# A change to a kernel

A Trainium2 kernel in raw Bass. Each change is traced through the code before it is run; then its result is given, and at the end why.

## The inputs

From the reference program:

~~~python
kernel_name = 'mk_adaln_d1_jaxref_r8_7c14a1'
~~~

The reference program's inputs, by name, type and shape:

~~~text
L0_attn_x: float32 [8, 512, 128]
L0_attn_A: float32 [64, 64]
L0_attn_Bw: float32 [64, 128]
L0_attn_Bb: float32 [64]
L0_attn_Cw: float32 [128, 64]
L0_attn_Cb: float32 [128]
L0_attn_Dw: float32 [128, 128]
L0_attn_Db: float32 [128]
L0_attn_W_ih: float32 [384, 128]
L0_attn_b_ih: float32 [384]
L0_attn_W_hh: float32 [384, 128]
L0_attn_b_hh: float32 [384]
L0_attn_proj_w: float32 [128, 128]
L0_attn_proj_b: float32 [128]
L0_attn_gate_w: float32 [2, 128]
L0_attn_gate_b: float32 [2]
L0_ffn_gate_w: float32 [8, 128]
L0_ffn_w1: float32 [8, 128, 512]
L0_ffn_b1: float32 [8, 512]
L0_ffn_w2: float32 [8, 512, 128]
L0_ffn_b2: float32 [8, 128]
L0_c: float32 [8, 128]
L0_wmod: float32 [128, 768]
~~~

## The kernel

This version passes the check below.

~~~python
import concourse.bass as bass
from concourse import mybir
from contextlib import ExitStack
F32 = mybir.dt.float32
BF16 = mybir.dt.bfloat16
ALU = mybir.AluOpType
ACT = mybir.ActivationFunctionType
AX = mybir.AxisListType
P = 128
B = 8
T = 16
NT = 32
SSM = 64
E = 8
FC = 4
EPS = 1e-5
ZS_COLS = 2 * B
BANK = 512
WIDE = 96
KB = 3
W_HH, W_IH, W_B, W_DG = 0, 3 * P, 6 * P, 7 * P
W_PROJ = W_DG + P + 2
W_ROUTE = W_PROJ + P
W_MOD = W_ROUTE + E
W_ALL = W_MOD + 6 * P
BI_OUT = 0
BI_B2 = BI_OUT + 2 * P + 2
BI_ALL = BI_B2 + E * P
CB_IN, CB_HN, CB_IH, CB_HH = 0, 1, 2, 5
CB_ALL = 8
C_ID, C_SCORE = 0, P
C_ALL = C_SCORE + E
Y_S, Y_G, Y_R = 0, P, P + 2
FFN0 = 12
SEED_STEPS = 4
BIAS_STEPS = 9
LOOP_FIRST, LOOP_TURNS = 4, 13
def adaln_kernel(nc, x, silu_in, weights, ssm_weights, w1, b1, w2, col_bias, bias_a, bias_b,
                 bias_const, const, out):
    ctx = ExitStack()
    with ctx:
        def sb(name, shape, dt=F32):
            return ctx.enter_context(nc.sbuf_tensor(name, shape, dt))
        def bank(name):
            return ctx.enter_context(nc.psum_tensor(name, [P, 512], F32))
        def sem(name):
            return ctx.enter_context(nc.semaphore(name))
        x_sb = sb("x_sb", [P, NT * P])
        w_sb = sb("w_sb", [P, W_ALL])
        ws_sb = sb("ws_sb", [SSM, SSM + P])
        w1_sb = sb("w1_sb", [P, E * FC * P])
        w2_sb = sb("w2_sb", [P, E * FC * P])
        b1_sb = sb("b1_sb", [P, E * FC])
        cb_sb = sb("cb_sb", [P, CB_ALL])
        gate_bias = sb("gate_bias", [P, 3])
        r_seed = sb("r_seed", [P, P])
        zs_seed = sb("zs_seed", [P, T * ZS_COLS])
        const_sb = sb("const_sb", [P, C_ALL])
        ba_sb = sb("ba_sb", [KB, BI_ALL])
        bb_sb = sb("bb_sb", [KB, BI_ALL])
        bc_sb = sb("bc_sb", [KB, KB])
        part_f = sb("part_f", [KB, BI_ALL])
        part_b = sb("part_b", [KB, BI_ALL], BF16)
        bias_bf = sb("bias_bf", [KB, BI_ALL], BF16)
        ones_bf = sb("ones_bf", [KB, P], BF16)
        ct_sb = sb("ct_sb", [P, B])
        ct_sig = sb("ct_sig", [P, B])
        ct_tok = sb("ct_tok", [P, P])
        mod = sb("mod", [P, 6 * P])
        mod_a = sb("mod_a", [P, 2 * P])
        mod_s = sb("mod_s", [P, 2 * P])
        h_hist = sb("h_hist", [P, 2, P + WIDE - B])
        zeros = sb("zeros", [P, P])
        s_hist = sb("s_hist", [SSM, 2, P])
        in_sb = sb("in_sb", [P, 2, P])
        sigr_sb = sb("sigr_sb", [P, 2, B])
        sig_sb = sb("sig_sb", [P, 2, ZS_COLS])
        a1_sb = sb("a1_sb", [P, 2, B])
        a2_sb = sb("a2_sb", [P, 2, B])
        zh_sb = sb("zh_sb", [P, 2, B])
        n_sb = sb("n_sb", [P, 2, B])
        v_sb = sb("v_sb", [P, 2, B])
        eps = sb("eps", [P, 1])
        half = sb("half", [P, 1])
        st1 = sb("st1", [P, 6])
        ve1 = sb("ve1", [P, 1])
        ve2 = sb("ve2", [P, 1])
        mv1 = sb("mv1", [P, 2])
        rs1 = sb("rs1", [P, 1])
        xn1 = sb("xn1", [P, P])
        xc1 = sb("xc1", [P, P])
        h1 = sb("h1", [P, P])
        h1T = sb("h1T", [P, 2, P])
        g_sb = sb("g_sb", [P, 2])
        yr_sb = sb("yr_sb", [P, P])
        mix = sb("mix", [P, P])
        mixg = sb("mixg", [P, P])
        x1_sb = sb("x1_sb", [P, 2, P])
        st2 = sb("st2", [P, 6])
        mv2 = sb("mv2", [P, 2])
        rs2 = sb("rs2", [P, 1])
        xn2 = sb("xn2", [P, P])
        xc2 = sb("xc2", [P, P])
        h2 = sb("h2", [P, P])
        h2T = sb("h2T", [P, 2, P])
        lmax = sb("lmax", [P, 1])
        ld = sb("ld", [P, E])
        sp = sb("sp", [P, E])
        sn = sb("sn", [P, E])
        rn = sb("rn", [P, E])
        ex = sb("ex", [P, E])
        esum = sb("esum", [P, 1])
        prob = sb("prob", [P, 1])
        score = sb("score", [P, E])
        top = sb("top", [P, 1])
        sel = sb("sel", [P, 2, E])
        hid_a = sb("hid_a", [P, 2, P])
        hid_b = sb("hid_b", [P, 2, P])
        acc = sb("acc", [P, 2, P])
        accg = sb("accg", [P, P])
        o_sb = sb("o_sb", [P, 2, P])
        r_bank, zs_bank = bank("r_bank"), bank("zs_bank")
        hn_bank = bank("hn_bank")
        hid_bank = [bank("hid_bank_a"), bank("hid_bank_b")]
        y_bank = [bank("y_bank0"), bank("y_bank1")]
        work = bank("work")
        c_loaded, s_loaded, m_loaded = sem("c_loaded"), sem("s_loaded"), sem("m_loaded")
        x0_loaded, w_loaded, x_loaded = sem("x0_loaded"), sem("w_loaded"), sem("x_loaded")
        w1_loaded, w2_loaded = sem("w1_loaded"), sem("w2_loaded")
        bias_step, ones_set = sem("bias_step"), sem("ones_set")
        ct_sig_done, ct_done, ct_ready = sem("ct_sig_done"), sem("ct_done"), sem("ct_ready")
        mod_filled, mod_copied, mod_step, mod_ready = (
            sem("mod_filled"), sem("mod_copied"), sem("mod_step"), sem("mod_ready"))
        state_zeroed, half_set, hist_cleared = sem("state_zeroed"), sem("half_set"), sem("hist_cleared")
        r_ready, z_ready, hn_ready = sem("r_ready"), sem("z_ready"), sem("hn_ready")
        sigr_ready, sig_ready = sem("sigr_ready"), sem("sig_ready")
        r_seeded, zs_seeded, seed_step = sem("r_seeded"), sem("zs_seeded"), sem("seed_step")
        a1_done, a2_ready, hs_ready = sem("a1_done"), sem("a2_ready"), sem("hs_ready")
        tanh_ready, v_done, h_ready = sem("tanh_ready"), sem("v_done"), sem("h_ready")
        ve1_done, ve2_done, rs1_ready, rs2_ready = sem("ve1_done"), sem("ve2_done"), sem("rs1_ready"), sem("rs2_ready")
        ln1_step, ln1_ready, h1_step, h1_ready = sem("ln1_step"), sem("ln1_ready"), sem("h1_step"), sem("h1_ready")
        h1T_filled, h1T_ready, in_filled, in_ready = (
            sem("h1T_filled"), sem("h1T_ready"), sem("in_filled"), sem("in_ready"))
        y_filled, gates_ready, yr_ready, mix_ready = (
            sem("y_filled"), sem("gates_ready"), sem("yr_ready"), sem("mix_ready"))
        mixg_done, x1_ready, ln2_step, ln2_ready = sem("mixg_done"), sem("x1_ready"), sem("ln2_step"), sem("ln2_ready")
        h2_step, h2_ready, h2T_filled, h2T_ready = sem("h2_step"), sem("h2_ready"), sem("h2T_filled"), sem("h2T_ready")
        logits_filled, lmax_done, ld_ready, sp_ready = (
            sem("logits_filled"), sem("lmax_done"), sem("ld_ready"), sem("sp_ready"))
        route_step, sel_ready = sem("route_step"), sem("sel_ready")
        w1a_ready, w1b_ready, relu_a_ready, relu_b_ready = (
            sem("w1a_ready"), sem("w1b_ready"), sem("relu_a_ready"), sem("relu_b_ready"))
        w2_done, acc_done, accg_done, o_ready, stored = (
            sem("w2_done"), sem("acc_done"), sem("accg_done"), sem("o_ready"),
            [sem("stored0"), sem("stored1")])
        def ge(eng, s, n):
            if not isinstance(n, int) or n > 0:
                eng.wait_ge(s, n)
        def exists(tile):
            return not isinstance(tile, int) or 0 <= tile < NT
        def slots(eng, slot):
            for c in range(LOOP_FIRST):
                slot(c, c % 2, c // 2)
            with eng.Fori(0, LOOP_TURNS) as i:
                for q in range(2):
                    slot(i * 2 + (LOOP_FIRST + q), q, i + LOOP_FIRST // 2)
            for c in range(LOOP_FIRST + 2 * LOOP_TURNS, NT + 2):
                slot(c, c % 2, c // 2)
        def ffn_steps(c, q, t, lag):
            n = t - FFN0 - lag
            back = 0
            while n < 0:
                n += T
                back += 1
            return c - 1 - back, (q + 1 + back) % 2, n
        def prev(q, t):
            return (q, (t - 1) * B) if t else (1 - q, (T - 1) * B)
        def r_cols(q, t, width=B):
            return slice(q * P + t * B, q * P + t * B + width)
        def z_cols(q, t, width=B):
            at = (q * T + t) * ZS_COLS
            return slice(at, min(at + width, BANK))
        def s_cols(q, t):
            at = (q * T + t) * ZS_COLS + B
            return slice(at, at + B)
        def zs_half(q):
            return zs_bank[:, q * T * ZS_COLS:(q + 1) * T * ZS_COLS]
        mod_sa, mod_ca, mod_ga, mod_sb, mod_cb, mod_gb = (mod[:, k * P:(k + 1) * P] for k in range(6))
        ident = const_sb[:, C_ID:C_ID + P]
        ones_tok = ones_bf[:, :]
        block = ctx.enter_context(nc.Block())
        @block.sync
        def _(eng):
            eng.dma_start(ct_sb[:, :], silu_in[:, :]).then_inc(c_loaded, 16)
            eng.dma_start(x_sb[:, 0:P], x[:, 0:P]).then_inc(x0_loaded, 16)
            eng.dma_start(const_sb[:, :], const[:, :]).then_inc(s_loaded, 16)
            eng.dma_start(ws_sb[:, :], ssm_weights[:, :]).then_inc(s_loaded, 16)
            eng.dma_start(cb_sb[:, :], col_bias[:, :]).then_inc(s_loaded, 16)
            eng.dma_start(b1_sb[:, :], b1[:, :]).then_inc(s_loaded, 16)
            eng.dma_start(x_sb[:, P:], x[:, P:]).then_inc(x_loaded, 16)
            eng.dma_start(w1_sb[:, :], w1[:, :]).then_inc(w1_loaded, 16)
            eng.dma_start(w2_sb[:, :], w2[:, :]).then_inc(w2_loaded, 16)
            def slot(c, q, pair):
                j = c - 2
                if exists(j):
                    ge(eng, o_ready, j + 1)
                    if isinstance(j, int):
                        dst = out[:, j * P:(j + 1) * P]
                    else:
                        dst = out[:, bass.ds(j * P, P)]
                    eng.dma_start(dst, o_sb[:, q, :]).then_inc(stored[q], 16)
            slots(eng, slot)
            for q in range(2):
                eng.wait_ge(stored[q], 16 * NT // 2)
        @block.gpsimd
        def _(eng):
            eng.memset(h_hist[:, :, :], 0.0).then_inc(state_zeroed, 1)
            eng.memset(s_hist[:, 1, (T - 1) * B:], 0.0).then_inc(state_zeroed, 1)
            eng.memset(zeros[:, :], 0.0).then_inc(half_set, 1)
            eng.memset(half[:, :], -0.5).then_inc(half_set, 1)
            eng.memset(eps[:, :], EPS).then_inc(half_set, 1)
            eng.wait_ge(half_set, 3)
            def rstd(j, mv, ve, rs, step, ve_done, rs_ready):
                ge(eng, step, 2 * j + 2)
                nc.gpsimd.tensor_tensor(ve[:, :], mv[:, 1:2], eps[:, :], ALU.add).then_inc(ve_done, 1)
                ge(eng, ve_done, j + 1)
                nc.gpsimd.tensor_tensor(rs[:, :], ve[:, :], half[:, :], ALU.pow).then_inc(rs_ready, 1)
            def pre(j):
                rstd(j, mv1, ve1, rs1, ln1_step, ve1_done, rs1_ready)
                if isinstance(j, int) and j == 0:
                    eng.wait_ge(mod_ready, 1)
                ge(eng, ln1_ready, j + 1)
                ge(eng, h1T_filled, j)
                nc.gpsimd.tensor_tensor(xc1[:, :], xn1[:, :], mod_ca, ALU.mult).then_inc(h1_step, 1)
                ge(eng, h1_step, j + 1)
                nc.gpsimd.tensor_tensor(h1[:, :], xc1[:, :], mod_sa, ALU.add).then_inc(h1_ready, 1)
            def slot(c, q, pair):
                if exists(c + 1):
                    pre(c + 1)
                if exists(c - 1) and exists(c + 1):
                    ge(eng, y_filled, c)
                    ge(eng, h_ready, c * T + 1)
                    nc.gpsimd.tensor_tensor(h_hist[:, 1 - q, 0:P], zeros[:, :], zeros[:, :],
                                            ALU.add).then_inc(hist_cleared, 1)
                j = c - 1
                if exists(j):
                    ge(eng, mix_ready, j + 1)
                    nc.gpsimd.tensor_tensor(mixg[:, :], mix[:, :], mod_ga, ALU.mult).then_inc(mixg_done, 1)
                    ge(eng, mixg_done, j + 1)
                    xs = x_sb[:, j * P:(j + 1) * P] if isinstance(j, int) else x_sb[:, bass.ds(j * P, P)]
                    nc.gpsimd.tensor_tensor(x1_sb[:, 1 - q, :], mixg[:, :], xs, ALU.add).then_inc(x1_ready, 1)
                    rstd(j, mv2, ve2, rs2, ln2_step, ve2_done, rs2_ready)
                    ge(eng, ln2_ready, j + 1)
                    nc.gpsimd.tensor_tensor(xc2[:, :], xn2[:, :], mod_cb, ALU.mult).then_inc(h2_step, 1)
                    ge(eng, h2_step, j + 1)
                    nc.gpsimd.tensor_tensor(h2[:, :], xc2[:, :], mod_sb, ALU.add).then_inc(h2_ready, 1)
                j = c - 2
                if exists(j):
                    ge(eng, acc_done, E * (j + 1))
                    ge(eng, o_ready, j)
                    nc.gpsimd.tensor_tensor(accg[:, :], acc[:, q, :], mod_gb, ALU.mult).then_inc(accg_done, 1)
                    ge(eng, accg_done, j + 1)
                    ge(eng, stored[q], pair * 16 - 16)
                    nc.gpsimd.tensor_tensor(o_sb[:, q, :], accg[:, :], x1_sb[:, q, :], ALU.add).then_inc(o_ready, 1)
            pre(0)
            slots(eng, slot)
        @block.scalar
        def _(eng):
            eng.dma_start(w_sb[:, W_MOD:], weights[:, W_MOD:]).then_inc(m_loaded, 16)
            eng.dma_start(ba_sb[:, :], bias_a[:, :]).then_inc(w_loaded, 16)
            eng.dma_start(bb_sb[:, :], bias_b[:, :]).then_inc(w_loaded, 16)
            eng.dma_start(bc_sb[:, :], bias_const[:, :]).then_inc(w_loaded, 16)
            eng.dma_start(w_sb[:, 0:W_MOD], weights[:, 0:W_MOD]).then_inc(w_loaded, 16)
            eng.wait_ge(c_loaded, 16)
            nc.scalar.activation(ct_sig[:, :], ct_sb[:, :], ACT.Sigmoid).then_inc(ct_sig_done, 1)
            for k in range(2):
                eng.wait_ge(mod_filled, k + 1)
                nc.scalar.copy(mod[:, k * 3 * P:(k + 1) * 3 * P],
                               (r_bank, zs_bank)[k][:, 0:3 * P]).then_inc(mod_copied, 1)
            def pre_transposed(j, q):
                ge(eng, h1T_filled, j + 1)
                nc.scalar.copy(h1T[:, q, :], work[:, 0:P]).then_inc(h1T_ready, 1)
            def pre_input(j, q):
                ge(eng, in_filled, j + 1)
                nc.scalar.activation(in_sb[:, q, :], work[:, 0:P], ACT.Identity,
                                     bias=cb_sb[:, CB_IN:CB_IN + 1]).then_inc(in_ready, 1)
            def seed_r(q):
                nc.scalar.copy(r_bank[:, r_cols(q, 0, P)], r_seed[:, :]).then_inc(r_seeded, 1)
            def slot(c, q, pair):
                for t in range(T):
                    g = c * T + t
                    if exists(c):
                        ge(eng, r_ready, g + 1)
                        nc.scalar.activation(sigr_sb[:, t % 2, :], r_bank[:, r_cols(q, t)],
                                             ACT.Sigmoid).then_inc(sigr_ready, 1)
                        ge(eng, z_ready, g + 1)
                        nc.scalar.activation(sig_sb[:, t % 2, :], zs_bank[:, z_cols(q, t, ZS_COLS)],
                                             ACT.Sigmoid).then_inc(sig_ready, 1)
                    j, jq, s = ffn_steps(c, q, t, 1)
                    if exists(j):
                        ge(eng, w1a_ready, j * T + s + 1)
                        ge(eng, w2_done, j * T + s - 1)
                        u = s // 2 * FC + s % 2 * 2
                        nc.scalar.activation(hid_a[:, s % 2, :], hid_bank[0][:, 0:P], ACT.Relu,
                                             bias=b1_sb[:, u:u + 1]).then_inc(relu_a_ready, 1)
                    if exists(c + 1):
                        if t == 2:
                            seed_r(1 - q)
                        if t == 6:
                            pre_transposed(c + 1, 1 - q)
                        if t == 8:
                            pre_input(c + 1, 1 - q)
                    j = c - 1
                    if exists(j):
                        if t == 2:
                            ge(eng, y_filled, j + 1)
                            nc.scalar.activation(g_sb[:, :], work[:, Y_G:Y_G + 2], ACT.Sigmoid).then_inc(gates_ready, 1)
                            ge(eng, gates_ready, j + 1)
                            nc.scalar.activation(yr_sb[:, :], work[:, Y_R:Y_R + P], ACT.Copy,
                                                 scale=g_sb[:, 1:2]).then_inc(yr_ready, 1)
                        if t == 11:
                            ge(eng, h2T_filled, j + 1)
                            nc.scalar.copy(h2T[:, 1 - q, :], work[:, 0:P]).then_inc(h2T_ready, 1)
                        if t == 14:
                            ge(eng, ld_ready, j + 1)
                            ge(eng, sel_ready, j)
                            nc.scalar.activation(sp[:, :], ld[:, :], ACT.Sigmoid).then_inc(sp_ready, 1)
                            nc.scalar.activation(sn[:, :], ld[:, :], ACT.Sigmoid, scale=-1.0).then_inc(sp_ready, 1)
                    if exists(c):
                        ge(eng, a2_ready, g + 1)
                        nc.scalar.activation(n_sb[:, t % 2, :], a2_sb[:, t % 2, :], ACT.Tanh).then_inc(tanh_ready, 1)
            eng.wait_ge(seed_step, SEED_STEPS)
            eng.wait_ge(mod_copied, 2)
            seed_r(0)
            pre_transposed(0, 0)
            pre_input(0, 0)
            slots(eng, slot)
        @block.vector
        def _(eng):
            eng.wait_ge(ct_sig_done, 1)
            nc.vector.tensor_tensor(ct_sig[:, :], ct_sig[:, :], ct_sb[:, :], ALU.mult).then_inc(ct_done, 1)
            eng.wait_ge(ct_done, 1)
            nc.vector.tensor_copy(ct_tok[:, :].rearrange("p (t b) -> p t b", b=B),
                                  ct_sig[:, :].unsqueeze(1).to_broadcast([P, T, B])).then_inc(ct_ready, 1)
            def layer_norm(j, xs, st, mv, rs, xn, step, rs_ready, ready, part):
                if part == 0:
                    nc.vector.bn_stats(st[:, :], xs).then_inc(step, 1)
                if part == 1:
                    if isinstance(j, int):
                        ge(eng, step, 2 * j + 1)
                    nc.vector.bn_aggr(mv[:, :], st[:, :]).then_inc(step, 1)
                if part == 2:
                    ge(eng, rs_ready, j + 1)
                    nc.vector.tensor_scalar(xn[:, :], xs, mv[:, 0:1], rs[:, 0:1],
                                            ALU.subtract, ALU.mult).then_inc(ready, 1)
            def pre(j, part):
                xs = x_sb[:, j * P:(j + 1) * P] if isinstance(j, int) else x_sb[:, bass.ds(j * P, P)]
                if part == 2:
                    ge(eng, h1_step, j)
                layer_norm(j, xs, st1, mv1, rs1, xn1, ln1_step, rs1_ready, ln1_ready, part)
            eng.wait_ge(x0_loaded, 16)
            for part in range(3):
                pre(0, part)
            eng.wait_ge(mod_copied, 2)
            pair = mod[:, :].rearrange("p (s k n) -> p s k n", k=3, n=P)
            ma = mod_a[:, :].rearrange("p (s n) -> p s n", n=P)
            ms = mod_s[:, :].rearrange("p (s n) -> p s n", n=P)
            nc.vector.tensor_scalar(pair[:, :, 1, :], pair[:, :, 1, :], 1.0, None, ALU.add).then_inc(mod_step, 1)
            nc.vector.tensor_scalar(ms, pair[:, :, 2, :], 0.0, 2.0, ALU.is_ge, ALU.mult).then_inc(mod_step, 1)
            nc.vector.scalar_tensor_tensor(out=ma, in0=pair[:, :, 2, :], scalar=-1.0, in1=pair[:, :, 2, :],
                                           op0=ALU.mult, op1=ALU.max).then_inc(mod_step, 1)
            eng.wait_ge(mod_step, 3)
            nc.vector.tensor_scalar(ma, ma, 0.25, None, ALU.max).then_inc(mod_step, 1)
            eng.wait_ge(mod_step, 4)
            nc.vector.scalar_tensor_tensor(out=pair[:, :, 2, :], in0=ms, scalar=-1.0, in1=ma,
                                           op0=ALU.add, op1=ALU.mult).then_inc(mod_ready, 1)
            eng.wait_ge(s_loaded, 64)
            eng.wait_ge(half_set, 3)
            nc.vector.tensor_tensor(gate_bias[:, :], cb_sb[:, CB_IH:CB_IH + 3], cb_sb[:, CB_HH:CB_HH + 3],
                                    ALU.add).then_inc(seed_step, 1)
            eng.wait_ge(seed_step, 1)
            nc.vector.tensor_scalar(r_seed[:, :], zeros[:, :], gate_bias[:, 0:1], None, ALU.add).then_inc(seed_step, 1)
            seed_v = zs_seed[:, :].rearrange("p (t g b) -> p t g b", g=2, b=B)
            zero_v = zeros[:, :].rearrange("p (t b) -> p t b", b=B)
            for g in range(2):
                nc.vector.tensor_scalar(seed_v[:, :, g, :], zero_v, gate_bias[:, 1 + g:2 + g], None,
                                        ALU.add).then_inc(seed_step, 1)
            eng.wait_ge(seed_step, SEED_STEPS)
            eng.wait_ge(mod_copied, 2)
            def seed_zs(q):
                return nc.vector.tensor_copy(zs_half(q), zs_seed[:, :]).then_inc(zs_seeded, 1)
            seed_zs(0)
            nc.vector.memset(ones_bf[:, :], 1.0).then_inc(ones_set, 1)
            eng.wait_ge(w_loaded, 64)
            n = 0
            def step(ins):
                nonlocal n
                n += 1
                ins.then_inc(bias_step, 1)
                eng.wait_ge(bias_step, n)
            step(nc.vector.tensor_tensor(part_f[:, :], ba_sb[:, :], bb_sb[:, :], ALU.add))
            for k in range(3):
                mask = bc_sb[:, k:k + 1]
                step(nc.vector.tensor_copy(part_b[:, :], part_f[:, :]))
                if k == 0:
                    step(nc.vector.tensor_scalar(bias_bf[:, :], part_b[:, :], mask, None, ALU.mult))
                else:
                    step(nc.vector.scalar_tensor_tensor(out=bias_bf[:, :], in0=part_b[:, :], scalar=mask,
                                                        in1=bias_bf[:, :], op0=ALU.mult, op1=ALU.add))
                if k < 2:
                    step(nc.vector.tensor_tensor(part_f[:, :], part_f[:, :], part_b[:, :], ALU.subtract))
            eng.wait_ge(x_loaded, 16)
            eng.wait_ge(state_zeroed, 2)
            def route(j, jq, t):
                if t == 13:
                    ge(eng, logits_filled, j + 1)
                    nc.vector.reduce_max(lmax[:, :], work[:, 0:E], AX.X).then_inc(lmax_done, 1)
                    ge(eng, lmax_done, j + 1)
                    nc.vector.tensor_scalar(ld[:, :], work[:, 0:E], lmax[:, 0:1], None,
                                            ALU.subtract).then_inc(ld_ready, 1)
                if t == 14:
                    ge(eng, ld_ready, j + 1)
                    nc.vector.scalar_tensor_tensor(out=score[:, :], in0=ld[:, :], scalar=0.0,
                                                   in1=const_sb[:, C_SCORE:C_SCORE + E],
                                                   op0=ALU.is_ge, op1=ALU.mult).then_inc(route_step, 1)
                    ge(eng, route_step, 6 * j + 1)
                    nc.vector.reduce_max(top[:, :], score[:, :], AX.X).then_inc(route_step, 1)
                if t == 15:
                    ge(eng, sp_ready, 2 * j + 2)
                    nc.vector.reciprocal(rn[:, :], sn[:, :]).then_inc(route_step, 1)
                    ge(eng, route_step, 6 * j + 3)
                    nc.vector.tensor_tensor(ex[:, :], sp[:, :], rn[:, :], ALU.mult).then_inc(route_step, 1)
                    ge(eng, route_step, 6 * j + 4)
                    nc.vector.reduce_sum(esum[:, :], ex[:, :], AX.X).then_inc(route_step, 1)
                    ge(eng, route_step, 6 * j + 5)
                    nc.vector.reciprocal(prob[:, :], esum[:, :]).then_inc(route_step, 1)
                    ge(eng, route_step, 6 * j + 6)
                    nc.vector.tensor_scalar(sel[:, jq, :], score[:, :], top[:, 0:1], prob[:, 0:1],
                                            ALU.is_equal, ALU.mult).then_inc(sel_ready, 1)
            def slot(c, q, pair):
                for t in range(T):
                    g = c * T + t
                    pq, pc = prev(q, t)
                    k = t % 2
                    cols = slice(t * B, (t + 1) * B)
                    if exists(c):
                        ge(eng, sigr_ready, g + 1)
                        ge(eng, hn_ready, g + 1)
                        if t == 0:
                            ge(eng, in_ready, c + 1)
                        nc.vector.scalar_tensor_tensor(out=a1_sb[:, k, :], in0=hn_bank[:, 0:B],
                                                       scalar=cb_sb[:, CB_HN:CB_HN + 1], in1=sigr_sb[:, k, :],
                                                       op0=ALU.add, op1=ALU.mult).then_inc(a1_done, 1)
                        ge(eng, a1_done, g + 1)
                        nc.vector.tensor_tensor(a2_sb[:, k, :], a1_sb[:, k, :], in_sb[:, q, cols],
                                                ALU.add).then_inc(a2_ready, 1)
                        ge(eng, sig_ready, g + 1)
                        nc.vector.tensor_tensor(s_hist[:, q, cols], zs_bank[0:SSM, s_cols(q, t)],
                                                sig_sb[0:SSM, k, B:2 * B], ALU.mult).then_inc(hs_ready, 1)
                        if t == 2 and exists(c + 1):
                            seed_zs(1 - q)
                        ge(eng, h_ready, g)
                        if not isinstance(c, int):
                            if t == 1:
                                ge(eng, ln1_step, 2 * c + 3)
                            if t == 6:
                                ge(eng, ln2_step, 2 * c - 1)
                        nc.vector.tensor_tensor(zh_sb[:, k, :], sig_sb[:, k, 0:B],
                                                h_hist[:, pq, pc:pc + B], ALU.mult)
                        ge(eng, tanh_ready, g + 1)
                        nc.vector.scalar_tensor_tensor(out=v_sb[:, k, :], in0=sig_sb[:, k, 0:B], scalar=-1.0,
                                                       in1=n_sb[:, k, :], op0=ALU.add, op1=ALU.mult).then_inc(v_done, 1)
                        ge(eng, v_done, g + 1)
                        if t == 0:
                            ge(eng, hist_cleared, c - 1)
                        nc.vector.tensor_tensor(h_hist[:, q, cols], zh_sb[:, k, :], v_sb[:, k, :],
                                                ALU.subtract).then_inc(h_ready, 1)
                    j, jq, s = ffn_steps(c, q, t, 0)
                    if exists(j):
                        ge(eng, w1b_ready, j * T + s + 1)
                        ge(eng, w2_done, j * T + s - 1)
                        u = s // 2 * FC + s % 2 * 2 + 1
                        nc.vector.tensor_scalar(hid_b[:, s % 2, :], hid_bank[1][:, 0:P], b1_sb[:, u:u + 1], 0.0,
                                                ALU.add, ALU.max).then_inc(relu_b_ready, 1)
                    j, jq, s = ffn_steps(c, q, t, 4)
                    if exists(j) and s % 2 == 0:
                        e = s // 2
                        ge(eng, w2_done, j * T + 2 * e + 2)
                        if e == 0:
                            ge(eng, sel_ready, j + 1)
                            ge(eng, o_ready, j - 1)
                            nc.vector.tensor_scalar(acc[:, jq, :], y_bank[0][:, 0:P], sel[:, jq, 0:1], None,
                                                    ALU.mult).then_inc(acc_done, 1)
                        else:
                            ge(eng, acc_done, E * j + e)
                            nc.vector.scalar_tensor_tensor(out=acc[:, jq, :], in0=y_bank[e % 2][:, 0:P],
                                                           scalar=sel[:, jq, e:e + 1], in1=acc[:, jq, :],
                                                           op0=ALU.mult, op1=ALU.add).then_inc(acc_done, 1)
                    if exists(c + 1) and t in (0, 1, 3):
                        pre(c + 1, min(t, 2))
                    j = c - 1
                    if exists(j):
                        if t == 3:
                            ge(eng, yr_ready, j + 1)
                            ge(eng, mixg_done, j)
                            nc.vector.scalar_tensor_tensor(out=mix[:, :], in0=work[:, Y_S:Y_S + P],
                                                           scalar=g_sb[:, 0:1], in1=yr_sb[:, :],
                                                           op0=ALU.mult, op1=ALU.add).then_inc(mix_ready, 1)
                        if t in (5, 6, 8):
                            if t == 5:
                                ge(eng, x1_ready, j + 1)
                            if t == 8:
                                ge(eng, h2_step, j)
                            layer_norm(j, x1_sb[:, 1 - q, :], st2, mv2, rs2, xn2, ln2_step, rs2_ready, ln2_ready, min(t - 5, 2))
                        if t >= 13:
                            route(j, 1 - q, t)
            slots(eng, slot)
        @block.tensor
        def _(eng):
            mm = nc.tensor.matmul
            eng.wait_ge(ct_ready, 1)
            eng.wait_ge(m_loaded, 16)
            for k in range(2):
                gate = (r_bank, zs_bank)[k]
                wm = w_sb[:, W_MOD + k * 3 * P:W_MOD + (k + 1) * 3 * P]
                mm(gate[:, 0:3 * P], ct_tok[:, :], wm, start=True, stop=True)
                mm(gate[:, 3 * P:BANK], ct_tok[:, :], wm[:, 0:BANK - 3 * P],
                   start=False, stop=True, skip_group_check=True).then_inc(mod_filled, 1)
            def pre(j, q, part):
                if part == 0:
                    ge(eng, h1_ready, j + 1)
                    nc.tensor.transpose(work[:, 0:P], h1[:, :], ident).then_inc(h1T_filled, 1)
                if part == 1:
                    ge(eng, h1T_ready, j + 1)
                    mm(work[:, 0:P], w_sb[:, W_IH + 2 * P:W_IH + 3 * P], h1T[:, q, :],
                       start=True, stop=True).then_inc(in_filled, 1)
                if part == 2:
                    ge(eng, r_seeded, j + 1)
                    mm(r_bank[:, r_cols(q, 0, P)], w_sb[:, W_IH:W_IH + P], h1T[:, q, :],
                       start=False, stop=True, skip_group_check=True)
                if part in (3, 4):
                    g = part - 3
                    w = (W_IH + P, W_B)[g]
                    ge(eng, zs_seeded, j + 1)
                    mm(zs_half(q).rearrange("p (t g b) -> p t g b", g=2, b=B)[:, :, g, :], w_sb[:, w:w + P],
                       h1T[:, q, :], start=False, stop=True, skip_group_check=True)
            eng.wait_ge(s_loaded, 64)
            pre(0, 0, 0)
            eng.wait_ge(w_loaded, 64)
            for part in range(1, 5):
                pre(0, 0, part)
            eng.wait_ge(state_zeroed, 2)
            def state_space(q, t, pq, pc):
                mm(zs_bank[0:SSM, s_cols(q, t)], ws_sb[:, 0:SSM], s_hist[:, pq, pc:pc + B],
                   start=False, stop=True, skip_group_check=True)
            state_space(0, 0, 1, (T - 1) * B)
            eng.wait_ge(bias_step, BIAS_STEPS)
            eng.wait_ge(ones_set, 1)
            loaded = []
            def slot(c, q, pair):
                for t in range(T):
                    g = c * T + t
                    pq, pc = prev(q, t)
                    if exists(c):
                        ge(eng, h_ready, g)
                        if t == 1:
                            ge(eng, hist_cleared, c - 1)
                        h = h_hist[:, pq, pc:pc + WIDE]
                        mm(r_bank[:, r_cols(q, t, WIDE)], w_sb[:, W_HH:W_HH + P], h,
                           start=False, stop=True, skip_group_check=True).then_inc(r_ready, 1)
                        mm(hn_bank[:, 0:WIDE], w_sb[:, W_HH + 2 * P:W_HH + 3 * P], h,
                           start=True, stop=True).then_inc(hn_ready, 1)
                        z_at = z_cols(q, t, WIDE)
                        mm(zs_bank[:, z_at], w_sb[:, W_HH + P:W_HH + 2 * P], h[:, 0:z_at.stop - z_at.start],
                           start=False, stop=True, skip_group_check=True).then_inc(z_ready, 1)
                    j, jq, s = ffn_steps(c, q, t, 2)
                    if exists(j):
                        if not loaded:
                            eng.wait_ge(w2_loaded, 16)
                            loaded.append(1)
                        e = s // 2
                        y = y_bank[e % 2][:, 0:P]
                        if s % 2 == 0:
                            ge(eng, acc_done, E * j + e - 1)
                            mm(y, ones_tok, bias_bf[:, BI_B2 + e * P:BI_B2 + (e + 1) * P], start=True, stop=False)
                        u = (e * FC + s % 2 * 2) * P
                        ge(eng, relu_a_ready, j * T + s + 1)
                        mm(y, hid_a[:, s % 2, :], w2_sb[:, u:u + P], start=False, stop=False)
                        ge(eng, relu_b_ready, j * T + s + 1)
                        mm(y, hid_b[:, s % 2, :], w2_sb[:, u + P:u + 2 * P], start=False,
                           stop=s % 2 == 1).then_inc(w2_done, 1)
                    j = c - 1
                    if exists(j):
                        jq = 1 - q
                        if t == 0:
                            ge(eng, ld_ready, j)
                            mm(work[:, 0:2 * P + 2], ones_tok, bias_bf[:, BI_OUT:BI_OUT + 2 * P + 2],
                               start=True, stop=False)
                            mm(work[:, 0:P + 2], h1T[:, jq, :], w_sb[:, W_DG:W_DG + P + 2], start=False, stop=False)
                        if t == 1:
                            mm(work[:, Y_R:Y_R + P], h_hist[:, jq, 0:P], w_sb[:, W_PROJ:W_PROJ + P],
                               start=False, stop=False)
                            mm(work[:, Y_S:Y_S + P], s_hist[:, jq, :], ws_sb[:, SSM:SSM + P],
                               start=False, stop=True).then_inc(y_filled, 1)
                        if t == 10:
                            ge(eng, h2_ready, j + 1)
                            if exists(c + 1):
                                ge(eng, in_ready, c + 2)
                            nc.tensor.transpose(work[:, 0:P], h2[:, :], ident).then_inc(h2T_filled, 1)
                        if t == 12:
                            ge(eng, h2T_ready, j + 1)
                            mm(work[:, 0:E], h2T[:, jq, :], w_sb[:, W_ROUTE:W_ROUTE + E],
                               start=True, stop=True).then_inc(logits_filled, 1)
                    if exists(c + 1):
                        if t == 5:
                            ge(eng, mix_ready, c)
                            pre(c + 1, 1 - q, 0)
                        if t == 7:
                            pre(c + 1, 1 - q, 1)
                    j, jq, s = ffn_steps(c, q, t, 0)
                    u = (s // 2 * FC + s % 2 * 2) * P
                    if exists(j):
                        if not loaded:
                            eng.wait_ge(w1_loaded, 16)
                        if s == 0:
                            ge(eng, h2T_ready, j + 1)
                        ge(eng, relu_a_ready, j * T + s)
                        mm(hid_bank[0][:, 0:P], w1_sb[:, u:u + P], h2T[:, jq, :],
                           start=True, stop=True).then_inc(w1a_ready, 1)
                        ge(eng, relu_b_ready, j * T + s)
                    nt = t + 1
                    recur = exists(c) and (nt < T or exists(c + 1))
                    if recur:
                        ge(eng, hs_ready, g + 1)
                        if t == 2 and exists(c + 1):
                            ge(eng, zs_seeded, c + 2)
                    if exists(j):
                        mm(hid_bank[1][:, 0:P], w1_sb[:, u + P:u + 2 * P], h2T[:, jq, :],
                           start=True, stop=True).then_inc(w1b_ready, 1)
                    if recur:
                        state_space(q if nt < T else 1 - q, nt % T, q, t * B)
                    if exists(c + 1) and 8 <= t <= 10:
                        pre(c + 1, 1 - q, t - 6)
            slots(eng, slot)
def kernel(**inputs):
    import numpy as np
    import concourse.bacc as bacc
    from concourse.bass_utils import run_bass_kernel_spmd
    a = {k.removeprefix("L0_"): np.asarray(v) for k, v in inputs.items()}
    f32 = np.float32
    def zeros(*shape):
        return np.zeros(shape, f32)
    x = a["attn_x"].reshape(B, NT, T, P).transpose(2, 0, 1, 3).reshape(P, NT * P)
    bw = zeros(P, P)
    bw[:, 0:SSM] = a["attn_Bw"].T
    weights = np.concatenate([a["attn_W_hh"].T, a["attn_W_ih"].T, bw, a["attn_Dw"].T, a["attn_gate_w"].T,
                              a["attn_proj_w"].T, a["ffn_gate_w"].T, a["wmod"]], axis=1)
    ssm_weights = np.concatenate([a["attn_A"].T, a["attn_Cw"].T], axis=1)
    w1 = a["ffn_w1"].transpose(1, 0, 2).reshape(P, E * FC * P)
    w2 = a["ffn_w2"].reshape(E, FC, P, P).transpose(2, 0, 1, 3).reshape(P, E * FC * P)
    b1 = a["ffn_b1"].reshape(E * FC, P).T
    bb = zeros(P)
    bb[0:SSM] = a["attn_Bb"]
    b_ih, b_hh = a["attn_b_ih"].reshape(3, P), a["attn_b_hh"].reshape(3, P)
    col_bias = np.stack([b_ih[2], b_hh[2], b_ih[0], b_ih[1], bb, b_hh[0], b_hh[1], zeros(P)], axis=1)
    def rows(out_row, b2):
        return np.tile(np.concatenate([out_row, b2]), (KB, 1))
    bias_a = rows(np.concatenate([a["attn_Cb"], a["attn_gate_b"], a["attn_proj_b"]]), a["ffn_b2"].reshape(-1))
    bias_b = rows(np.concatenate([a["attn_Db"], zeros(2), zeros(P)]), zeros(E * P))
    part_mask = np.eye(KB, dtype=f32)
    const = zeros(P, C_ALL)
    const[:, C_ID:C_ID + P] = np.eye(P, dtype=f32)
    const[:, C_SCORE:C_SCORE + E] = np.arange(E, 0, -1, dtype=f32)
    arrays = dict(x=x, silu_in=a["c"].T, weights=weights, ssm_weights=ssm_weights, w1=w1, b1=b1, w2=w2,
                  col_bias=col_bias, bias_a=bias_a, bias_b=bias_b, bias_const=part_mask, const=const)
    nc = bacc.Bacc("TRN2", target_bir_lowering=False, num_devices=1)
    feeds, args = {}, []
    for name, array in arrays.items():
        array = np.ascontiguousarray(array)
        feeds[f"in_{name}"] = array
        args.append(nc.dram_tensor(f"in_{name}", array.shape, mybir.dt.from_np(array.dtype),
                                   kind="ExternalInput").ap())
    args.append(nc.dram_tensor("out_0", (P, NT * P), F32, kind="ExternalOutput").ap())
    adaln_kernel(nc, *args)
    r = run_bass_kernel_spmd(nc, [feeds], core_ids=[0])
    o = np.asarray(r.results[0]["out_0"]).reshape(T, B, NT, P)
    return np.ascontiguousarray(o.transpose(1, 2, 0, 3).reshape(B, NT * T, P))
~~~

## The check

Each version is built for the chip and then run in the instruction-level simulator with its race detector on. The run must end, and the outputs must be finite and agree with the reference within bounds. A version can fail by a data race, a semaphore race, a deadlock, NaN or inf, wrong values, a read of memory that it has not written, or a refusal by the build. The simulator fills memory that was never written with NaN and refuses most reads of bytes that still belong to an earlier tile. The race detector takes semaphore waits and drains, with what follows from them, as order. Queue order serves between TensorE's matmuls and transposes, except in the row-tile case below; on another engine it does not order a compute instruction's write after an earlier compute instruction's read, whatever the distance. It also counts as data races, when nothing orders them, two engines on one PSUM bank and 32-partition quadrant, reads included; two matmuls from different row tiles of one tiling mode into one bank and quadrant; and two Pool instructions in which different Q7 cores both read or both write the same 16 partitions, the cores being counted from each operand's start partition. A wait on an engine's compute instruction covers its earlier compute instructions. Most reads of SBUF or PSUM bytes last written under another tensor's name are refused, padding included.

## Change 1, to the kernel above

~~~diff
--- before.py
+++ after.py
@@ -147,7 +147,7 @@
         h2_step, h2_ready, h2T_filled, h2T_ready = sem("h2_step"), sem("h2_ready"), sem("h2T_filled"), sem("h2T_ready")
         logits_filled, lmax_done, ld_ready, sp_ready = (
             sem("logits_filled"), sem("lmax_done"), sem("ld_ready"), sem("sp_ready"))
-        route_step, sel_ready = sem("route_step"), sem("sel_ready")
+        route_step, prob_done, sel_ready = sem("route_step"), sem("prob_done"), sem("sel_ready")
         w1a_ready, w1b_ready, relu_a_ready, relu_b_ready = (
             sem("w1a_ready"), sem("w1b_ready"), sem("relu_a_ready"), sem("relu_b_ready"))
         w2_done, acc_done, accg_done, o_ready, stored = (
@@ -296,7 +296,9 @@
                         ge(eng, z_ready, g + 1)
                         nc.scalar.activation(sig_sb[:, t % 2, :], zs_bank[:, z_cols(q, t, ZS_COLS)],
                                              ACT.Sigmoid).then_inc(sig_ready, 1)
-                    j, jq, s = ffn_steps(c, q, t, 1)
+                        ge(eng, a2_ready, g + 1)
+                        nc.scalar.activation(n_sb[:, t % 2, :], a2_sb[:, t % 2, :], ACT.Tanh).then_inc(tanh_ready, 1)
+                    j, jq, s = ffn_steps(c, q, t, 0)
                     if exists(j):
                         ge(eng, w1a_ready, j * T + s + 1)
                         ge(eng, w2_done, j * T + s - 1)
@@ -326,9 +328,6 @@
                             ge(eng, sel_ready, j)
                             nc.scalar.activation(sp[:, :], ld[:, :], ACT.Sigmoid).then_inc(sp_ready, 1)
                             nc.scalar.activation(sn[:, :], ld[:, :], ACT.Sigmoid, scale=-1.0).then_inc(sp_ready, 1)
-                    if exists(c):
-                        ge(eng, a2_ready, g + 1)
-                        nc.scalar.activation(n_sb[:, t % 2, :], a2_sb[:, t % 2, :], ACT.Tanh).then_inc(tanh_ready, 1)
             eng.wait_ge(seed_step, SEED_STEPS)
             eng.wait_ge(mod_copied, 2)
             seed_r(0)
@@ -423,18 +422,19 @@
                     nc.vector.scalar_tensor_tensor(out=score[:, :], in0=ld[:, :], scalar=0.0,
                                                    in1=const_sb[:, C_SCORE:C_SCORE + E],
                                                    op0=ALU.is_ge, op1=ALU.mult).then_inc(route_step, 1)
-                    ge(eng, route_step, 6 * j + 1)
+                    ge(eng, route_step, 5 * j + 1)
                     nc.vector.reduce_max(top[:, :], score[:, :], AX.X).then_inc(route_step, 1)
                 if t == 15:
                     ge(eng, sp_ready, 2 * j + 2)
                     nc.vector.reciprocal(rn[:, :], sn[:, :]).then_inc(route_step, 1)
-                    ge(eng, route_step, 6 * j + 3)
+                    ge(eng, route_step, 5 * j + 3)
                     nc.vector.tensor_tensor(ex[:, :], sp[:, :], rn[:, :], ALU.mult).then_inc(route_step, 1)
-                    ge(eng, route_step, 6 * j + 4)
+                if t == 0:
+                    ge(eng, route_step, 5 * j + 4)
                     nc.vector.reduce_sum(esum[:, :], ex[:, :], AX.X).then_inc(route_step, 1)
-                    ge(eng, route_step, 6 * j + 5)
-                    nc.vector.reciprocal(prob[:, :], esum[:, :]).then_inc(route_step, 1)
-                    ge(eng, route_step, 6 * j + 6)
+                    ge(eng, route_step, 5 * j + 5)
+                    nc.vector.reciprocal(prob[:, :], esum[:, :]).then_inc(prob_done, 1)
+                    ge(eng, prob_done, j + 1)
                     nc.vector.tensor_scalar(sel[:, jq, :], score[:, :], top[:, 0:1], prob[:, 0:1],
                                             ALU.is_equal, ALU.mult).then_inc(sel_ready, 1)
             def slot(c, q, pair):
@@ -482,6 +482,8 @@
                         u = s // 2 * FC + s % 2 * 2 + 1
                         nc.vector.tensor_scalar(hid_b[:, s % 2, :], hid_bank[1][:, 0:P], b1_sb[:, u:u + 1], 0.0,
                                                 ALU.add, ALU.max).then_inc(relu_b_ready, 1)
+                    if t == 0 and exists(c - 2):
+                        route(c - 2, q, t)
                     j, jq, s = ffn_steps(c, q, t, 4)
                     if exists(j) and s % 2 == 0:
                         e = s // 2
@@ -573,7 +575,7 @@
                         z_at = z_cols(q, t, WIDE)
                         mm(zs_bank[:, z_at], w_sb[:, W_HH + P:W_HH + 2 * P], h[:, 0:z_at.stop - z_at.start],
                            start=False, stop=True, skip_group_check=True).then_inc(z_ready, 1)
-                    j, jq, s = ffn_steps(c, q, t, 2)
+                    j, jq, s = ffn_steps(c, q, t, 1)
                     if exists(j):
                         if not loaded:
                             eng.wait_ge(w2_loaded, 16)
~~~

### Trace

1. The hunks in order.
- Semaphore list: adds `prob_done`.
- Scalar: the Tanh into `n_sb` (wait `a2_ready`, increment `tanh_ready`) moves from the end of each turn t to just after the `sig_sb` Sigmoid. The `hid_a` Relu goes from lag 1 to lag 0.
- Scalar, end of turn: the old Tanh block is removed with its `a2_ready` wait.
- Vector `route`: `route_step` goes from 6 to 5 per j, `prob` now increments `prob_done`, and `esum`, `prob` and `sel` move to t == 0.
- Vector slot: calls `route(c - 2, q, t)` at t == 0, before the `acc` block.
- Tensor: the w2 step goes from lag 2 to lag 1 (`y_bank`, `w2_done`).

2. `prob_done`. One increment per j, and one wait `ge(eng, prob_done, j + 1)`, both on Vector. It starts at 0 and reaches 1 for j=0, so the count agrees. One more name needs no SBUF; the kernel's semaphore total grows by one and stays below the 256 on the core, of which some are reserved.

3. Tanh move, its own operands. Does `n_sb[:, t % 2]` still get overwritten only after its reader? Tanh at g waits `ge(eng, a2_ready, g + 1)`. Vector issues a2 of g after `ge(eng, v_done, g)` of turn g-1, so the v of g-2, which read that half, is covered. In the other direction, a2 of g overwrites the a2 that Tanh g-2 read, and Vector has already waited `tanh_ready` at g-1. Tanh's own operands are ordered.

4. Tanh move, what used to sit in front of it. In the old order, everything ACT did in turn t preceded `tanh_ready` g+1, and a wait on an engine's compute instruction covers its earlier compute instructions. The chain was `tanh_ready` g+1, then `h_ready` g+1, then PE's turn t+1, so every ACT access of turn t was ordered before PE's r, hn and z matmuls of turn t+1. In the new order only sigr, sig and Tanh are covered. The ACT accesses that now come after Tanh are the Relu, `seed_r`, `pre_transposed`, `pre_input`, the gates and yr, the `h2T` copy, and sp/sn. Each but sp/sn, whose tiles PE does not touch, needs its own order against PE.

5. Question: is `seed_r(1 - q)` at t == 2 ordered against PE's recurrent matmul into `r_bank`?
- Take c=0, q=0, t=2, g=2. ACT now issues sigr (wait `r_ready` 3), sig (`z_ready` 3), Tanh (`a2_ready` 3, giving `tanh_ready` 3), then `seed_r(1)`. There is no Relu, because j=-1 does not exist.
- `seed_r(1)` is `nc.scalar.copy(r_bank[:, r_cols(q, 0, P)], r_seed[:, :]).then_inc(r_seeded, 1)`. It writes columns 128..255 of `r_bank` on 128 partitions.
- Vector at g=2 waits `tanh_ready` 3, forms v, and writes h, giving `h_ready` 3. It has no wait on `r_seeded`.
- PE at t=3, g=3 has `ge(eng, h_ready, g)`, that is 3, and then `mm(r_bank[:, r_cols(q, t, WIDE)], ...)` writes columns 24..119 of the same bank, all four quadrants.
- Any other wait on PE between? At the end of turn 2 it waits `hs_ready` 3 and `zs_seeded` 2, both Vector increments. Vector's `seed_zs` at t=2 precedes its own `tanh_ready` wait and depends on `sig_ready` 3 at most. The first `r_seeded` wait for this seed is in `pre` part 2, at t=8.
So nothing orders the ACT write against the PE write at t=3. The columns differ, but `r_bank` is one 2 KiB bank. The Trainium skill's PSUM page says that a TensorE write and a ScalarE access collide on a bank and quadrant even at disjoint columns, and that the hardware does not arbitrate. The check counts this as a data race. The finding stands for c=0 on, and for each slot with a successor.

6. A middle trip, c=10, t=2. After Tanh, ACT also runs the Relu of ffn step s=6 (t-12+16) of j=8, and then `seed_r`. PE at t=3 still issues its r matmul on `h_ready` alone; its `relu_a_ready` waits come with w2, after that matmul. The gap is even wider here.

7. The other late ACT accesses.
- `pre_transposed` and `pre_input` read `work`. PE's next `work` writes wait `h1T_ready` at t=7 and `in_ready` at t=10, so both close.
- The gates and yr read `work` at t=2, and PE's next write at t=5 waits `mix_ready`, whose producer waited `yr_ready`.
- The `h2T` copy at t=11 closes with the `h2T_ready` wait at t=12.
- The Relu reads `hid_bank[0]`, and the next w1a waits `relu_a_ready`.
Only the seed has lost its order.

8. Relu at lag 0. It waits `w1a_ready` of the same turn, which PE issues in that turn after waiting `relu_a_ready` j*T+s, given by the previous turn. The wait `w2_done` j*T+s-1 asks for steps through s-2; at w2 lag 1 step s-2 is in PE's previous turn. No cycle forms. `hid_a[s % 2]` is released by that same wait.

9. w2 at lag 1. Steps 2e and 2e+1 run at turns 2e+13 and 2e+14 counted from the start of slot j+1, and acc e runs at 2e+16. The bank's next user, e+2, starts at 2e+17 and waits `acc_done` E*j+e+1, so acc e has finished. For j+1, e=0 waits 8(j+1)-1, which acc e=6 of j satisfies. No cycle and no bank overlap appear in `y_bank`.

10. `route`. Increments per j are score, top, rn, ex and esum, five in all; the waits 5j+1, 5j+3, 5j+4 and 5j+5 match. At t=0 of slot c, j=c-2 and jq=q; acc at lag 4 gives n=-16, hence j=c-2, parity q, s=0, and its `sel_ready` j+1 wait follows the new call. That wait also orders the later rewrites of `score`, `top` and `prob`. ACT's `sel_ready` j at t=14 is met at t=0 of the same slot. At c=33, `route(31)` runs, so the last trip is complete.

11. Weighing. The routing split and both lag changes close on their own counts, and no deadlock was found. The Tanh move takes `seed_r` out of the order that `tanh_ready` supplied, leaving a ScalarE write and a TensorE write on `r_bank` unordered from slot 0. The values would probably be right in another respect, since the columns differ, but the detector should report the bank conflict first. The forecast is a data race.

Verdict before the run: it fails with a data race (chance of passing: 4 in 100).

### Result

The version failed with a data race.

~~~text
PsumBankConflict: PSUM bank conflict (core 0): PE WRITE(r_bank) and the earlier Activation WRITE(r_bank) both use PSUM bank 0, partitions 0-31, and nothing orders them: the earlier instruction is Activation instruction #21 and engine PE is only synchronized with Activation instructions through #20.
Prior Instruction I-446 : ACT TensorCopy out=[dt.float32@r_bank_set+128:[[512, 128], [1, 128]]] in=[dt.float32@r_seed_set:[[128, 128], [1, 128]]]  update:S[r_seeded]++1
Current Instruction I-4717 :  PE Matmult wait:S[h_ready]>=3 out=[dt.float32@r_bank_set+24:[[512, 128], [1, 96]]] in=[dt.float32@h_hist_set+16:[[432, 128], [1, 96]], dt.float32@w_sb_set:[[1930, 128], [1, 128]]] start_tensor_calc=False stop_tensor_calc=True tile_size=(128, 128) tile_position=(0, 0)  update:S[r_ready]++1
~~~

## Trying a fix

Step 5 found this fault. PE, released by `h_ready` 3, writes `r_bank` columns 24 to 119 while the copy from `r_seed` to column 128, I-446, is unordered: PE is synchronized with Activation only through #20, and the seed is #21. A repair must put the seed before the Tanh that increments `tanh_ready`.

~~~diff
--- before.py
+++ after.py
@@ -297,4 +297,6 @@
                         nc.scalar.activation(sig_sb[:, t % 2, :], zs_bank[:, z_cols(q, t, ZS_COLS)],
                                              ACT.Sigmoid).then_inc(sig_ready, 1)
+                        if t == 2 and exists(c + 1):
+                            seed_r(1 - q)
                         ge(eng, a2_ready, g + 1)
                         nc.scalar.activation(n_sb[:, t % 2, :], a2_sb[:, t % 2, :], ACT.Tanh).then_inc(tanh_ready, 1)
@@ -307,6 +309,4 @@
                                              bias=b1_sb[:, u:u + 1]).then_inc(relu_a_ready, 1)
                     if exists(c + 1):
-                        if t == 2:
-                            seed_r(1 - q)
                         if t == 6:
                             pre_transposed(c + 1, 1 - q)
~~~

The seed now follows the `r_ready` wait of turn 2 and precedes its Tanh, so `tanh_ready`, then `h_ready`, order it before PE's write in turn 3. The seed waits on nothing new and `r_seeded` keeps one increment per slot, so no cycle should appear. The remaining risk is a second fault in the lag or routing changes that this conflict hid; their counts close when recounted, so a pass is expected. Chance of passing: 90 in 100.

The patched version passed the check.

The run confirms that issuing the seed before the Tanh closes the conflict and that the lag and routing changes pass together; none was run alone, and the patched version was not run on a chip. The patch cures the fault. It gives up only the Tanh and the Relu of t=2 going ahead of the seed. The forecast's "one increment per slot" is loose: slots 31 to 33 seed nothing. Its "must" is too strict: a wait on `r_seeded` in PE before its turn 3 matmul would also order the two writes.

## Why change 1 failed

The deciding rule stands in the check and on the Trainium skill's PSUM page: two engines on one bank and quadrant must be ordered, even at disjoint columns. Before the change the Tanh followed the seed, so the `tanh_ready` wait covered both. The page measured colliding ScalarE writes on trn2 as mostly dropped, with an error, so a chip whose accesses overlapped would be harmed.

The trace in hindsight. Step 5 decided it, and step 4 supplied the reason. One detail of step 5 is false: at c=0, t=2 `ffn_steps(c, q, t, 0)` gives j=-2, not j=-1; neither exists, so there is still no Relu. Step 7 is too general in two places. In slot 0 the t=10 block with the `in_ready` wait is skipped because j=-1, and there the Tanh of t=9, by way of `h_ready`, covers `pre_input` before PE's next `work` write in slot 1. In slots 31 and 32 nothing is transposed at t=5, and the next `work` write, at t=10, is ordered through `h2_ready`. Step 6 ties the `relu_a_ready` waits of turn 3 to w2 alone; the w1a matmul has one too, also after the r matmul, so the finding stands. Step 11 is too mild in saying values "would probably be right"; the PSUM page has colliding writes mostly dropped.

To carry over. When an instruction whose semaphore feeds another engine's chain is moved earlier on its queue, list each SBUF and PSUM access it now precedes and find, for each that conflicts with another engine's, another path of waits that orders the two. In PSUM, judge the conflict by bank and quadrant rather than by column.
